# A change to a kernel

A Trainium2 kernel in raw Bass. Each change is traced through the code before it is run; then its result is given, and at the end why.

## The inputs

The reference program's inputs, by name, type and shape:

~~~text
L0_attn_x: float32 [4, 1024, 128]
L0_attn_ema_out: float32 [128]
L0_attn_logit_decay: float32 []
L0_attn_log_tau: float32 []
L0_attn_log_blend: float32 []
L0_attn_logit_blend_seq: float32 []
L0_ffn_router_W: float32 [128, 8]
L0_ffn_router_b: float32 [8]
L0_ffn_W1: float32 [8, 128, 512]
L0_ffn_b1: float32 [8, 512]
L0_ffn_W2: float32 [8, 512, 128]
L0_ffn_b2: float32 [8, 128]
L0_c: float32 [4, 128]
L0_wmod: float32 [128, 768]
~~~

## The kernel

This version passes the check below. Parts that the changes do not touch are left out, as marked.

~~~python
import concourse.bass as bass
from concourse import mybir
from contextlib import ExitStack
f32, bf16, i32 = mybir.dt.float32, mybir.dt.bfloat16, mybir.dt.int32
ALU = mybir.AluOpType
ACT = mybir.ActivationFunctionType
AX = mybir.AxisListType
B, T, D = 4, 1024, 128
P = 128
NT = T // P
H = NT // 2
HALVES = 2 * B
GROUPS = [((2 * b, 2 * b + 1), 2 * b + 3) for b in range(B - 1)] + [((HALVES - 2,), HALVES), ((HALVES - 1,), HALVES + 1)]
RING = 6
E, F = 8, 512
FC = F // P
TOKENS = B * T
TILES = (TOKENS + E * (P - 1)) // P
REGION = TOKENS + P
DUMMY = TILES - TOKENS // P
H2, X1, GG, TOK = 0, D, 2 * D, 3 * D
ROW = 3 * D + 4
LN_EPS = 1e-5
GELU_A = 0.044715
GELU_C = 0.7978845608028654
MASKED = -4.0
SLOTS = 6
WINDOWS, WINDOW = TILES // SLOTS + 1, SLOTS + 2
SA, CA, GA, SB, CB, GB = range(6)
MOD_PARTS = ((0, 2), (2, 6))
WARM = 10
CONSTS = 13
def wait_for(eng, sem, value):
    if not (isinstance(value, int) and value <= 0):
        eng.wait_ge(sem, value)
def build(nc, x_d, ema_d, decay_d, tau_d, blend_d, seq_d, rw_d, rb_d, w1_d, b1_d, w2_d, b2_d, c_d, wmod_d, out_d):
    ctx = ExitStack()
    with ctx:
        def sb(name, shape, dt=f32):
            return ctx.enter_context(nc.sbuf_tensor(name, shape, dt))
        def sem(name):
            return ctx.enter_context(nc.semaphore(name))
        rows_d = nc.dram_tensor("expert_rows", [E * REGION + DUMMY * P, ROW], f32, kind="Internal").ap()
# ... lines 44 to 48 left out
        ones_h = sb("ones_h", [P, P], bf16)
# ... lines 50 to 52 left out
        exp_base = sb("exp_base", [P, NT, E])
        row128 = sb("row128", [1, E, TOKENS // P])
        upto = sb("upto", [1, E, E])
        tile_no = sb("tile_no", [1, WINDOWS * WINDOW])
        tok_no = sb("tok_no", [P, B * NT], i32)
        pad_row = sb("pad_row", [P, ROW])
        w1 = sb("w1", [P, E * F])
# ... lines 60 to 96 left out
        on = sb("on", [P, NT, D])
# ... lines 98 to 117 left out
        top = sb("top", [P, NT])
# ... lines 119 to 122 left out
        hot_sum = sb("hot_sum", [P, E], bf16)
# ... lines 124 to 127 left out
        cnt = sb("cnt", [1, E])
        cmp1 = sb("cmp1", [1, E, TOKENS // P])
        ntile = sb("ntile", [1, E])
        cum = sb("cum", [1, E, E])
        tend = sb("tend", [1, E])
        past = sb("past", [1, WINDOWS * WINDOW, E])
        past_n = sb("past_n", [1, WINDOWS * WINDOW, E])
        ek = sb("ek", [1, WINDOWS * WINDOW])
        skipped = sb("skipped", [1, WINDOWS * WINDOW])
        rk = sb("rk", [1, WINDOWS * WINDOW])
        rk2 = sb("rk2", [1, WINDOWS * WINDOW])
        tile_exp = sb("tile_exp", [1, WINDOWS * WINDOW], i32)
        tile_row = sb("tile_row", [1, WINDOWS * WINDOW], i32)
        pad_at = sb("pad_at", [1, E], i32)
        tb = [sb(f"tb{s}", [P, ROW]) for s in range(SLOTS)]
        ob = [sb(f"ob{s}", [P, D]) for s in range(SLOTS)]
        tok = [sb(f"tok{s}", [P, 1], i32) for s in range(SLOTS)]
# ... lines 145 to 150 left out
        banks = ctx.enter_context(nc.psum_tensor("banks", [P, 8, 512], f32))
# ... lines 152 to 155 left out
        p_ema = banks[:, 6, 0:H]
        p_logit = banks[:, 7, 0:NT * E].rearrange("p (t e) -> p t e", e=E)
        p_rank = banks[:, 7, NT * E:2 * NT * E].rearrange("p (t e) -> p t e", e=E)
        p_count = banks[:, 7, 0:E]
        p_b1 = banks[:, 7, 2 * NT * E:2 * NT * E + E * FC]
        p_h2T = [banks[:, a, 0:P] for a in (0, 1)]
        p_hid = [banks[:, a, :] for a in (2, 3)]
        p_y = [banks[:, a, 0:D] for a in (6, 7)]
        names = """ld_c ld_wmod ld_small ld_ema ld_w1 ld_w2 ld_b ld_b1 dummy_out pads_out b1_T b1_ok
            pool_own consts ema_sq ema_ss ema_cl ema_rn ema_n c_T c_exp c_sil mod_raw mod4_ok mod_ps mod_sb
            scal_e scal_ok dve_prep
            bn1 mv1_d var1_d pw1 nb1 xn1_d hm1_d h1_d sq_d wg_d th_d out2_d og_d ss_d ssc_d pwn on_d
            tr1 onT_d ema_d2 sim_d mx_d mx0_d fam1_d fam_d nov_d gate_d x1_d bn2 mv2_d var2_d pw2 nb2 xn2_d hm2_d h2_d
            tr2 h2T_d rt_d lg_d lmax_d lz_d lexp_d lsum_d top_d cand_d cmin_d hot_d rank_d hotn_d hots_d pl_d pl2_d posf_d pos_d
            gg_d cnt_d tab_own table_d
            t_h2T t_h2s t_w1s t_hid t_hidb t_hidr t_y t_y1 t_y2 t_fin put_turn""".split()
        S = {n: sem(n) for n in names}
        ld_xa = [sem(f"ld_xa{i}") for i in range(2)]
        ld_xr = [sem(f"ld_xr{i}") for i in range(2)]
        rows_out = [sem(f"rows_out{i}") for i in range(RING)]
        loaded = [sem(f"loaded{s}") for s in range(SLOTS)]
        stored = [sem(f"stored{s}") for s in range(SLOTS)]
        block = ctx.enter_context(nc.Block())
        def mod(u, which):
            return mods[:, u // 2, which:which + 1, :].to_broadcast([P, H, D])
        def mods_of(eng, u):
            eng.wait_ge(S["mod_sb"], 2 * (u // 2) + 2)
        def half(buf, u):
            a = H * (u % 2)
# ... lines 185 to 189 left out
        def run_at(u, work):
            if 0 <= u < HALVES:
                work(u)
        def router_at(m, work):
            for g, (units, at) in enumerate(GROUPS):
                if at == m:
                    work(g)
# ... lines 197 to 200 left out
        def tile_at(i, j, d):
            q = 2 + j - d
            return 6 * i + q, q % SLOTS, i + q // SLOTS
        def steps(eng, step, table=None):
            def window(i):
                if table is None:
                    return None
                at = table[0:1, i * WINDOW:i * WINDOW + WINDOW] if isinstance(i, int) else \
                    table[0:1, bass.ds(i * WINDOW, WINDOW)]
                _, values = nc.values_load_multi_w_load_instructions(
                    at, engines=[eng.engine], min_val=0, max_val=E - 1,
                    skip_runtime_bounds_check_because="the table is clamped to the experts on chip")
                return values
            first = window(0)
            for j in range(4, SLOTS):
                step(-1, j, lambda d: first[2 + j - d - SLOTS])
            for j in range(SLOTS):
                step(0, j, lambda d: first[2 + j - d])
            with eng.Fori(1, (TILES - 3) // SLOTS) as i:
                now = window(i)
                for j in range(SLOTS):
                    step(i, j, lambda d: now[2 + j - d])
            last = window((TILES - 3) // SLOTS)
            for j in range(3):
                step((TILES - 3) // SLOTS, j, lambda d: last[2 + j - d])
        def lives(i, j, d):
            n = tile_at(i, j, d)[0]
            return not isinstance(n, int) or 0 <= n < TILES
        @block.sync
        def _(sp):
            sp.dma_start(c4[:, :], c_d).then_inc(S["ld_c"], 16)
            def load_xa(u):
                if u >= 2:
                    sp.wait_ge(S["xn1_d"], u - 1)
                sp.dma_start(half(xa, u), half_x(u)).then_inc(ld_xa[u % 2], 16)
            def load_xr(u):
                if u >= 2:
                    sp.wait_ge(S["x1_d"], u - 1)
                sp.dma_start(half(xr, u), half_x(u)).then_inc(ld_xr[u % 2], 16)
            load_xa(0)
            sp.dma_start(wmod[:, :], wmod_d).then_inc(S["ld_wmod"], 16)
            load_xa(1)
            load_xr(0)
            load_xr(1)
            sp.wait_ge(S["consts"], CONSTS)
            sp.dma_start(rows_d[E * REGION:E * REGION + DUMMY * P, :].rearrange("(j p) c -> p j c", p=P),
                         pad_row[:, :].unsqueeze(1).to_broadcast([P, DUMMY, ROW])).then_inc(S["dummy_out"], 16)
            load_xa(2)
            load_xa(3)
            for u in range(2, HALVES):
                if u + 2 < HALVES:
                    load_xa(u + 2)
                load_xr(u)
            def rows_of(i):
                at = tile_row[0:1, i * WINDOW:i * WINDOW + WINDOW] if isinstance(i, int) else \
                    tile_row[0:1, bass.ds(i * WINDOW, WINDOW)]
                _, values = nc.values_load_multi_w_load_instructions(
                    at, engines=[sp.engine], min_val=0, max_val=E * REGION + (DUMMY - 1) * P,
                    skip_runtime_bounds_check_because="a tile's rows lie in a region whatever the counts are")
                return values
            sp.wait_ge(S["table_d"], 1)
            _, pads = nc.values_load_multi_w_load_instructions(
                pad_at[0:1, :], engines=[sp.engine], min_val=0, max_val=E * REGION - P,
                skip_runtime_bounds_check_because="an expert has at most all tokens")
            for e in range(E):
                sp.dma_start(rows_d[bass.ds(pads[e], P), :], pad_row[:, :]).then_inc(S["pads_out"], 16)
            at = rows_of(0)
            for n, q in enumerate(rows_out):
                sp.wait_ge(q, 16 * H * len(range(n, HALVES, RING)))
            sp.wait_ge(S["pads_out"], 16 * E)
            sp.wait_ge(S["dummy_out"], 16)
            def load(i, slot, at):
                if not isinstance(i, int) or i > 0:
                    sp.wait_ge(S["t_fin"], (i - 1) * SLOTS + slot + 1)
                sp.dma_start(tb[slot][:, :], rows_d[bass.ds(at[slot], P), :]).then_inc(loaded[slot], 16)
            for slot in range(SLOTS):
                load(0, slot, at)
            with sp.Fori(1, TILES // SLOTS) as i:
                at = rows_of(i)
                for slot in range(SLOTS):
                    load(i, slot, at)
            at = rows_of(TILES // SLOTS)
            for slot in range(TILES % SLOTS):
                load(TILES // SLOTS, slot, at)
            for slot in range(SLOTS):
                sp.wait_ge(stored[slot], 16 * ((TILES - 1 - slot) // SLOTS + 1))
        @block.gpsimd
        def _(pool):
            own = [0]
            def chain(ins):
                own[0] += 1
                ins.then_inc(S["pool_own"], 1)
                pool.wait_ge(S["pool_own"], own[0])
            def const(ins):
                ins.then_inc(S["consts"], 1)
            chain(pool.memset(ident[:, :], 0.0))
# ... lines 297 to 322 left out
            const(pool.iota(exp_less8[:, :, :], [[0, NT], [1, E]], **{**big, "base": -E}))
            const(pool.iota(exp_base[:, :, :], [[0, NT], [REGION, E]], **big))
            const(pool.iota(row128[:, :, :], [[0, E], [P, TOKENS // P]], **big))
            const(pool.iota(tile_no[:, :], [[SLOTS, WINDOWS], [1, WINDOW]], **big))
            const(pool.iota(tok_no[:, :], [[P, B * NT]], base=0, channel_multiplier=1))
            def pow_half(out, in_, done):
                pool.tensor_tensor(out, in_, minus_half[:, 0:in_.shape[1]], ALU.pow).then_inc(done, 1)
            def rstd1_of(u):
                pool.wait_ge(S["var1_d"], u + 1)
# ... lines 332 to 382 left out
            last_row = pool.snap(TOKENS - 1)
            def put(i, j, _):
                if not lives(i, j, 2):
                    return
                n, slot, rnd = tile_at(i, j, 2)
                pool.wait_ge(S["t_fin"], n + 1)
                pool.sem_inc(S["put_turn"], 1)
                pool.indirect_dma_start(out_rows, bass.IndirectOffsetOnAxis(ap=tok[slot][:, :], axis=0),
                                        ob[slot][:, :], None, bounds_check=last_row, oob_is_err=False)\
                    .then_inc(stored[slot], 16)
            steps(pool, put)
        @block.scalar
        def _(act):
            act.dma_start(ema[:, 0:1], ema_d.unsqueeze(1)).then_inc(S["ld_ema"], 16)
            act.wait_ge(S["c_T"], 1)
            act.activation(sil[:, 0, :], banks[:, 7, 0:B], ACT.Exp, scale=-1.0).then_inc(S["c_exp"], 1)
            act.dma_start(scal[:, 0:1], tau_d.unsqueeze(0).to_broadcast([P, 1])).then_inc(S["ld_small"], 16)
            act.dma_start(scal[:, 1:2], blend_d.unsqueeze(0).to_broadcast([P, 1])).then_inc(S["ld_small"], 16)
            act.dma_start(scal[:, 2:3], seq_d.unsqueeze(0).to_broadcast([P, 1])).then_inc(S["ld_small"], 16)
            act.dma_start(rw[:, :], rw_d).then_inc(S["ld_small"], 16)
            act.dma_start(b1_rows[:, :], b1_d.rearrange("e (c p) -> (e c) p", p=P)).then_inc(S["ld_b1"], 16)
            act.dma_start(rb[:, :], rb_d.unsqueeze(0).to_broadcast([P, E])).then_inc(S["ld_small"], 16)
            def normed(u, src, out, rstd, nbias, done):
                for t in range(H):
                    at = H * (u % 2) + t
# ... lines 408 to 413 left out
            def normed2(u):
                act.wait_ge(S["nb2"], u + 1)
                wait_for(act, S["hm2_d"], u - 1)
                normed(u, lambda t: rows_ring[u % RING][:, t, X1:X1 + D], xn2, rstd2, nbias2, S["xn2_d"])
# ... lines 418 to 446 left out
            def h2T_out(u):
                act.wait_ge(S["tr2"], u + 1)
                if u >= 2:
                    act.wait_ge(S["rt_d"], group_of(u - 2)[0] + 1)
                a = T // 2 * (u % 2)
                act.activation(h2T[:, a:a + T // 2], p_h2, ACT.Copy).then_inc(S["h2T_d"], 1)
            def router_exp(g):
                act.wait_ge(S["lz_d"], g + 1)
                n = tiles_of(g)
                act.activation(lexp[:, 0:n, :], lz[:, 0:n, :], ACT.Exp).then_inc(S["lexp_d"], 1)
            def row_gates(u):
                g, first = group_of(u)
                act.wait_ge(S["top_d"], g + 1)
                mods_of(act, u)
                src = mods[:, u // 2, GB, :]
                rows = rows_ring[u % RING]
                wait_for(act, rows_out[u % RING], 16 * H * (u // RING))
                for t in range(H):
                    act.activation(rows[:, t, GG:GG + D], src, ACT.Copy, scale=top[:, first + t:first + t + 1])
                toks = tok_no[:, u * H:u * H + H]
                act.activation(rows[:, :, TOK:TOK + 1].bitcast(i32).squeeze(2), toks, ACT.Copy).then_inc(S["gg_d"], 1)
# ... lines 468 to 478 left out
            for m in range(-1, HALVES):
# ... lines 480 to 497 left out
                if m == 0:
                    act.wait_ge(S["b1_T"], 1)
                    act.activation(b1[:, :], p_b1, ACT.Copy).then_inc(S["b1_ok"], 1)
                run_at(m + 1, onT_out)
                run_at(m + 2, square)
# ... lines 503 to 505 left out
                router_at(m, router_exp)
                if m % 2 == 1:
                    run_at(m - 3, row_gates)
            normed2(HALVES - 1)
            router_exp(len(GROUPS) - 2)
            row_gates(HALVES - 3)
            h2T_out(HALVES - 1)
            row_gates(HALVES - 2)
            router_exp(len(GROUPS) - 1)
            row_gates(HALVES - 1)
            act.wait_ge(S["table_d"], 1)
            act.wait_ge(S["ld_w1"], 16)
            def tile_step(i, j, expert):
                if lives(i, j, 0):
                    n, slot, _ = tile_at(i, j, 0)
                    wait_for(act, S["t_hid"], n - 1)
                    act.activation(w1s[slot % 2][:, :], w1[:, bass.ds(expert(0) * F, F)], ACT.Copy).then_inc(S["t_w1s"], 1)
                    act.wait_ge(S["t_h2T"], n + 1)
                    act.activation(h2s[slot % 2][:, :], p_h2T[slot % 2], ACT.Copy).then_inc(S["t_h2s"], 1)
                if lives(i, j, 1):
                    n, slot, _ = tile_at(i, j, 1)
                    act.wait_ge(S["t_hidb"], n + 1)
                    wait_for(act, S["t_y"], n - 1)
                    act.activation(hid[slot % 2][:, :], hidb[slot % 2][:, :], ACT.Relu).then_inc(S["t_hidr"], 1)
            steps(act, tile_step, tile_exp)
        @block.vector
        def _(dve):
            prep = [0]
            def chain(ins):
                prep[0] += 1
                ins.then_inc(S["dve_prep"], 1)
                dve.wait_ge(S["dve_prep"], prep[0])
# ... lines 538 to 587 left out
                dve.tensor_reduce(mx[:, at:at + 1], p_sim[t % 2][:, 0:(at + 1) * P], AX.X, ALU.max).then_inc(S["mx_d"], 1)
# ... lines 589 to 597 left out
                dve.scalar_tensor_tensor(half(fam, u), half(mx, u), w_seq, fam1[:, :], ALU.mult, ALU.add).then_inc(S["fam_d"], 1)
# ... lines 599 to 616 left out
            def bias2(u):
                dve.wait_ge(S["pw2"], u + 1)
                wait_for(dve, S["xn2_d"], u - 1)
                dve.scalar_tensor_tensor(half(nbias2, u), half(mv2, u)[:, :, 0], -1.0, half(rstd2, u), ALU.mult, ALU.mult)\
                   .then_inc(S["nb2"], 1)
            def scale2(u):
                dve.wait_ge(S["xn2_d"], u + 1)
                dve.wait_ge(S["mod_sb"], 2 * (u // 2) + 2)
                wait_for(dve, S["h2_d"], u - 1)
                dve.tensor_tensor(half(hm2, u), half(xn2, u), mod(u, CB), ALU.mult).then_inc(S["hm2_d"], 1)
            def router_a(g):
                n = tiles_of(g)
                dve.wait_ge(S["rt_d"], g + 1)
                dve.tensor_tensor(lg[:, 0:n, :], p_logit[:, 0:n, :], rb[:, :].unsqueeze(1).to_broadcast([P, n, E]), ALU.add)\
                   .then_inc(S["lg_d"], 1)
                dve.wait_ge(S["lg_d"], g + 1)
                dve.tensor_reduce(lmax[:, 0:n], lg[:, 0:n, :], AX.X, ALU.max).then_inc(S["lmax_d"], 1)
                dve.wait_ge(S["lmax_d"], g + 1)
                dve.tensor_tensor(lz[:, 0:n, :], lg[:, 0:n, :], of_value(lmax[:, 0:n], E), ALU.subtract).then_inc(S["lz_d"], 1)
                dve.wait_ge(S["lz_d"], g + 1)
                dve.scalar_tensor_tensor(cand[:, 0:n, :], lz[:, 0:n, :], 0.0, exp_less8[:, 0:n, :], ALU.is_equal, ALU.mult)\
                   .then_inc(S["cand_d"], 1)
                dve.wait_ge(S["cand_d"], g + 1)
                dve.tensor_reduce(cmin[:, 0:n], cand[:, 0:n, :], AX.X, ALU.min).then_inc(S["cmin_d"], 1)
                dve.wait_ge(S["cmin_d"], g + 1)
                dve.tensor_tensor(hot[:, 0:n, :], exp_less8[:, 0:n, :], of_value(cmin[:, 0:n], E), ALU.is_equal).then_inc(S["hot_d"], 1)
            def router_b(g):
                n = tiles_of(g)
                dve.wait_ge(S["lexp_d"], g + 1)
                dve.tensor_reduce(lsum[:, 0:n], lexp[:, 0:n, :], AX.X, ALU.add).then_inc(S["lsum_d"], 1)
                dve.wait_ge(S["lsum_d"], g + 1)
                wait_for(dve, S["gg_d"], GROUPS[g][0][0])
                dve.reciprocal(top[:, 0:n], lsum[:, 0:n]).then_inc(S["top_d"], 1)
# ... lines 650 to 652 left out
                dve.tensor_tensor(placed[:, 0:n, :], p_rank[:, 0:n, :], exp_base[:, 0:n, :], ALU.add).then_inc(S["pl_d"], 1)
# ... lines 654 to 657 left out
                dve.tensor_tensor(hot_sum[:, :], hot_sum[:, :], hot_new[:, :], ALU.add).then_inc(S["hots_d"], 1)
# ... lines 659 to 686 left out
            dve.wait_ge(S["ema_ss"], 1)
            dve.tensor_scalar(ema[:, 2:3], banks[:, 6, 0:1], 1e-24, None, ALU.max).then_inc(S["ema_cl"], 1)
            dve.wait_ge(S["scal_e"], 2)
            chain(dve.tensor_scalar(scal2[:, 4:5], scal2[:, 0:1], -1.0, None, ALU.mult))
            chain(dve.tensor_scalar(scal[:, 1:3], scal2[:, 1:3], 1.0, None, ALU.add))
            chain(dve.reciprocal(scal2[:, 5:7], scal[:, 1:3]))
            dve.tensor_scalar(scal[:, 1:3], scal2[:, 5:7], -1.0, 1.0, ALU.mult, ALU.add).then_inc(S["scal_ok"], 1)
            dve.wait_ge(S["ema_rn"], 1)
            dve.tensor_tensor(ema[:, 1:2], ema[:, 0:1], ema[:, 3:4], ALU.mult).then_inc(S["ema_n"], 1)
            alpha, w_seq, not_alpha, not_w = scal2[:, 5:6], scal2[:, 6:7], scal[:, 1:2], scal[:, 2:3]
            dve.wait_ge(S["scal_ok"], 1)
            dve.wait_ge(S["consts"], CONSTS)
            chain(dve.tensor_scalar(tile_no[:, :], tile_no[:, :], float(TILES - 1), None, ALU.min))
            for m in range(-1, HALVES):
                run_at(m, lambda u: nearest(u, 0))
                router_at(m - 1, place)
# ... lines 703 to 716 left out
                run_at(m, stats2)
                run_at(m + 3, stats1)
                router_at(m, router_b)
            router_at(HALVES - 1, place)
            bias2(HALVES - 1)
            router_a(len(GROUPS) - 2)
            scale2(HALVES - 1)
            router_b(len(GROUPS) - 2)
            place(len(GROUPS) - 2)
            router_a(len(GROUPS) - 1)
            router_b(len(GROUPS) - 1)
            place(len(GROUPS) - 1)
            own = [0]
            def tab(ins):
                own[0] += 1
                ins.then_inc(S["tab_own"], 1)
                dve.wait_ge(S["tab_own"], own[0])
            dve.wait_ge(S["cnt_d"], 1)
            tab(dve.tensor_copy(cnt[:, :], p_count[0:1, :]))
            tab(dve.tensor_tensor(cmp1[:, :, :], cnt[:, :].unsqueeze(2).to_broadcast([1, E, TOKENS // P]), row128[:, :, :], ALU.is_gt))
            tab(dve.tensor_reduce(ntile[:, :], cmp1[:, :, :], AX.X, ALU.add))
            tab(dve.tensor_tensor(cum[:, :, :], upto[:, :, :], ntile[:, :].unsqueeze(1).to_broadcast([1, E, E]), ALU.mult))
            tab(dve.tensor_reduce(tend[:, :], cum[:, :, :], AX.X, ALU.add))
            tab(dve.tensor_tensor(past[:, :, :], tile_no[:, :].unsqueeze(2).to_broadcast([1, WINDOWS * WINDOW, E]),
                                  tend[:, :].unsqueeze(1).to_broadcast([1, WINDOWS * WINDOW, E]), ALU.is_ge))
            tab(dve.tensor_reduce(ek[:, :], past[:, :, :], AX.X, ALU.add))
            tab(dve.tensor_tensor(past_n[:, :, :], past[:, :, :], ntile[:, :].unsqueeze(1).to_broadcast([1, WINDOWS * WINDOW, E]), ALU.mult))
            tab(dve.tensor_reduce(skipped[:, :], past_n[:, :, :], AX.X, ALU.add))
            tab(dve.tensor_tensor(rk[:, :], tile_no[:, :], skipped[:, :], ALU.subtract))
            tab(dve.tensor_scalar(rk2[:, :], rk[:, :], float(P), None, ALU.mult))
            tab(dve.scalar_tensor_tensor(tile_row[:, :], ek[:, :], float(REGION), rk2[:, :], ALU.mult, ALU.add))
            tab(dve.tensor_scalar(tile_exp[:, :], ek[:, :], float(E - 1), None, ALU.min))
            dve.tensor_tensor(pad_at[:, :], cnt[:, :], exp_base[0:1, 0, :], ALU.add).then_inc(S["table_d"], 1)
            dve.wait_ge(S["table_d"], 1)
            dve.wait_ge(S["ld_b"], 16)
            dve.wait_ge(S["b1_ok"], 1)
            def tile_step(i, j, expert):
                if lives(i, j, 1):
                    n, slot, _ = tile_at(i, j, 1)
                    dve.wait_ge(S["t_hid"], n + 1)
                    wait_for(dve, S["t_hidr"], n - 1)
                    bias = b1[:, bass.ds(expert(1) * FC, FC)].unsqueeze(2).to_broadcast([P, FC, P])
                    dve.tensor_tensor(hidb[slot % 2][:, :].rearrange("p (c n) -> p c n", c=FC),
                                      p_hid[slot % 2].rearrange("p (c n) -> p c n", c=FC), bias, ALU.add)\
                       .then_inc(S["t_hidb"], 1)
                if lives(i, j, 2):
                    n, slot, rnd = tile_at(i, j, 2)
                    dve.wait_ge(S["t_y"], n + 1)
                    dve.tensor_tensor(y1[:, :], p_y[slot % 2], b2[:, bass.ds(expert(2) * D, D)], ALU.add).then_inc(S["t_y1"], 1)
                    wait_for(dve, stored[slot], rnd * 16)
                    dve.tensor_copy(tok[slot][:, :], tb[slot][:, TOK:TOK + 1].bitcast(i32))
                    dve.wait_ge(S["t_y1"], n + 1)
                    dve.tensor_tensor(y2[:, :], y1[:, :], tb[slot][:, GG:GG + D], ALU.mult).then_inc(S["t_y2"], 1)
                    dve.wait_ge(S["t_y2"], n + 1)
                    dve.tensor_tensor(ob[slot][:, :], y2[:, :], tb[slot][:, X1:X1 + D], ALU.add).then_inc(S["t_fin"], 1)
            steps(dve, tile_step, tile_exp)
        @block.tensor
        def _(pe):
            pe.wait_ge(S["consts"], 1)
            pe.wait_ge(S["ld_c"], 16)
            pe.transpose(banks[:, 7, 0:B], c4[:, :], ident[0:B, 0:B]).then_inc(S["c_T"], 1)
            pe.wait_ge(S["c_sil"], 1)
            pe.wait_ge(S["ld_wmod"], 16)
            pe.matmul(p_mod4[:, 0:512], sil[:, 3, :], wmod[:, 0:512], start=True, stop=True)
            pe.matmul(p_mod4[:, 512:6 * D], sil[:, 3, :], wmod[:, 512:6 * D], start=True, stop=True).then_inc(S["mod_raw"], 1)
            def spread(b, part):
                first, last = MOD_PARTS[part]
                pe.matmul(p_sim[(b + 1) % 2][:, 512 * part:512 * part + (last - first) * D], pick[:, b, :],
                          mod4[:, first:last, :].rearrange("b a d -> b (a d)"), start=True, stop=True).then_inc(S["mod_ps"], 1)
            pe.wait_ge(S["consts"], 3)
            pe.wait_ge(S["mod4_ok"], 1)
# ... lines 788 to 811 left out
            def turn_h2(u):
                pe.wait_ge(S["h2_d"], u + 1)
                wait_for(pe, S["h2T_d"], u)
                for t in range(H):
                    ins = pe.transpose(p_h2[:, t * P:(t + 1) * P], rows_ring[u % RING][:, t, H2:H2 + D], ident[:, :])
                ins.then_inc(S["tr2"], 1)
# ... lines 818 to 835 left out
            def ema_sims(u):
                wait_for(pe, S["fam_d"], u)
                a = T // 2 * (u % 2)
                for t in range(H):
# ... lines 840 to 842 left out
            def router(g):
                wait_for(pe, S["pl_d"], g)
                if g == 0:
                    pe.wait_ge(S["b1_ok"], 1)
                for n, u in enumerate(GROUPS[g][0]):
                    pe.wait_ge(S["h2T_d"], u + 1)
                    for t in range(H):
                        at = H * (u % 2) + t
                        ins = pe.matmul(p_logit[:, H * n + t, :], h2T[:, at * P:(at + 1) * P], rw[:, :], start=True, stop=True)
                ins.then_inc(S["rt_d"], 1)
            def rank(g):
                pe.wait_ge(S["hot_d"], g + 1)
                wait_for(pe, S["hots_d"], g)
                n = tiles_of(g)
                pe.matmul(p_rank[:, 0:n, :], before_h[:, :], hot[:, 0:n, :], start=True, stop=False)
                for t in range(n - 1):
                    pe.matmul(p_rank[:, t + 1:n, :], ones_h[:, :], hot[:, t:t + 1, :].to_broadcast([P, n - 1 - t, E]),
                              start=False, stop=False)
                pe.matmul(p_rank[:, 0:n, :], ones_h[:, :], hot_sum[:, :].unsqueeze(1).to_broadcast([P, n, E]),
                          start=False, stop=True).then_inc(S["rank_d"], 1)
            for m in range(-1, HALVES):
                run_at(m, sims)
                run_at(m, ema_sims)
                router_at(m, router)
                run_at(m, keep_warm)
                run_at(m + 1, turn_on)
                run_at(m - 1, turn_h2)
                router_at(m, rank)
            router(len(GROUPS) - 2)
            rank(len(GROUPS) - 2)
            turn_h2(HALVES - 1)
            router(len(GROUPS) - 1)
            rank(len(GROUPS) - 1)
            pe.wait_ge(S["pl_d"], len(GROUPS))
            pe.wait_ge(S["hots_d"], len(GROUPS))
            pe.matmul(p_count, ones_h[:, :], hot_sum[:, :], start=True, stop=True).then_inc(S["cnt_d"], 1)
            pe.wait_ge(S["table_d"], 1)
            pe.wait_ge(S["ld_w1"], 16)
            pe.wait_ge(S["ld_w2"], 16)
            def tile_step(i, j, expert):
                if lives(i, j, 0):
                    n, slot, rnd = tile_at(i, j, 0)
                    pe.wait_ge(loaded[slot], (rnd + 1) * 16)
                    wait_for(pe, S["t_h2s"], n - 1)
                    pe.transpose(p_h2T[slot % 2], tb[slot][:, H2:H2 + D], ident[:, :]).then_inc(S["t_h2T"], 1)
                if lives(i, j, 1):
                    n, slot, _ = tile_at(i, j, 1)
# ... lines 890 to 901 left out
                        ins = pe.matmul(p_y[slot % 2], hid[slot % 2][:, c * P:(c + 1) * P],
                                        w2[:, bass.ds(expert(2) * (FC * D) + c * D, D)], start=(c == 0), stop=(c == FC - 1))
                    ins.then_inc(S["t_y"], 1)
            steps(pe, tile_step, tile_exp)
_INS = ["L0_attn_x", "L0_attn_ema_out", "L0_attn_logit_decay", "L0_attn_log_tau", "L0_attn_log_blend",
        "L0_attn_logit_blend_seq", "L0_ffn_router_W", "L0_ffn_router_b", "L0_ffn_W1", "L0_ffn_b1", "L0_ffn_W2",
        "L0_ffn_b2", "L0_c", "L0_wmod"]
def kernel(**inputs):
# ... lines 910 to 914 left out
    for name in _INS:
# ... lines 916 to 918 left out
        args.append(nc.dram_tensor(f"in_{name}", a.shape, mybir.dt.from_np(a.dtype), kind="ExternalInput").ap())
    args.append(nc.dram_tensor("out_x", (B, T, D), f32, kind="ExternalOutput").ap())
# ... lines 921 to 923 left out
~~~

## The check

Each version is built for the chip and then run in the instruction-level simulator with its race detector on. The run must end, and the outputs must be finite and agree with the reference within bounds. A version can fail by a data race, a semaphore race, a deadlock, NaN or inf, wrong values, a read of memory that it has not written, or a refusal by the build. The simulator fills memory that was never written with NaN and refuses most reads of bytes that still belong to an earlier tile.

## Change 1, to the kernel above

~~~diff
--- before.py
+++ after.py
@@ -26,10 +26,13 @@
 MASKED = -4.0
 SLOTS = 6
 WINDOWS, WINDOW = TILES // SLOTS + 1, SLOTS + 2
+EARLY = (TOKENS // 2 - E * (P - 1)) // P
+LATE = (WINDOWS - 1) * WINDOW
+assert EARLY == WINDOW
 SA, CA, GA, SB, CB, GB = range(6)
 MOD_PARTS = ((0, 2), (2, 6))
 WARM = 10
-CONSTS = 13
+CONSTS = 15
 def wait_for(eng, sem, value):
     if not (isinstance(value, int) and value <= 0):
         eng.wait_ge(sem, value)
@@ -53,7 +56,8 @@
         exp_base = sb("exp_base", [P, NT, E])
         row128 = sb("row128", [1, E, TOKENS // P])
         upto = sb("upto", [1, E, E])
-        tile_no = sb("tile_no", [1, WINDOWS * WINDOW])
+        early_no = sb("early_no", [1, EARLY])
+        tile_no = sb("tile_no", [1, LATE])
         tok_no = sb("tok_no", [P, B * NT], i32)
         pad_row = sb("pad_row", [P, ROW])
         w1 = sb("w1", [P, E * F])
@@ -130,14 +134,30 @@
         ntile = sb("ntile", [1, E])
         cum = sb("cum", [1, E, E])
         tend = sb("tend", [1, E])
-        past = sb("past", [1, WINDOWS * WINDOW, E])
-        past_n = sb("past_n", [1, WINDOWS * WINDOW, E])
-        ek = sb("ek", [1, WINDOWS * WINDOW])
-        skipped = sb("skipped", [1, WINDOWS * WINDOW])
-        rk = sb("rk", [1, WINDOWS * WINDOW])
-        rk2 = sb("rk2", [1, WINDOWS * WINDOW])
+        past = sb("past", [1, LATE, E])
+        past_n = sb("past_n", [1, LATE, E])
+        ek = sb("ek", [1, LATE])
+        skipped = sb("skipped", [1, LATE])
+        rk = sb("rk", [1, LATE])
+        rk2 = sb("rk2", [1, LATE])
         tile_exp = sb("tile_exp", [1, WINDOWS * WINDOW], i32)
         tile_row = sb("tile_row", [1, WINDOWS * WINDOW], i32)
+        left = sb("left", [1, E])
+        beside = sb("beside", [1, E])
+        cnt0 = sb("cnt0", [1, E])
+        cmp0 = sb("cmp0", [1, E, TOKENS // 2 // P])
+        full = sb("full", [1, E])
+        cum0 = sb("cum0", [1, E, E])
+        fend = sb("fend", [1, E])
+        past0 = sb("past0", [1, EARLY, E])
+        past0_n = sb("past0_n", [1, EARLY, E])
+        ek0 = sb("ek0", [1, EARLY])
+        skipped0 = sb("skipped0", [1, EARLY])
+        rk0 = sb("rk0", [1, EARLY])
+        rk02 = sb("rk02", [1, EARLY])
+        room = sb("room", [1, E])
+        room2 = sb("room2", [1, E])
+        done = sb("done", [1, E + 1])
         pad_at = sb("pad_at", [1, E], i32)
         tb = [sb(f"tb{s}", [P, ROW]) for s in range(SLOTS)]
         ob = [sb(f"ob{s}", [P, D]) for s in range(SLOTS)]
@@ -156,18 +176,18 @@
         p_ema = banks[:, 6, 0:H]
         p_logit = banks[:, 7, 0:NT * E].rearrange("p (t e) -> p t e", e=E)
         p_rank = banks[:, 7, NT * E:2 * NT * E].rearrange("p (t e) -> p t e", e=E)
-        p_count = banks[:, 7, 0:E]
+        p_count = banks[:, 7, 3 * NT * E:3 * NT * E + E]
         p_b1 = banks[:, 7, 2 * NT * E:2 * NT * E + E * FC]
-        p_h2T = [banks[:, a, 0:P] for a in (0, 1)]
+        p_h2T = [banks[:, a, 0:P] for a in (0, 6)]
         p_hid = [banks[:, a, :] for a in (2, 3)]
-        p_y = [banks[:, a, 0:D] for a in (6, 7)]
+        p_y = [banks[:, a, 0:D] for a in (4, 5)]
         names = """ld_c ld_wmod ld_small ld_ema ld_w1 ld_w2 ld_b ld_b1 dummy_out pads_out b1_T b1_ok
             pool_own consts ema_sq ema_ss ema_cl ema_rn ema_n c_T c_exp c_sil mod_raw mod4_ok mod_ps mod_sb
             scal_e scal_ok dve_prep
             bn1 mv1_d var1_d pw1 nb1 xn1_d hm1_d h1_d sq_d wg_d th_d out2_d og_d ss_d ssc_d pwn on_d
             tr1 onT_d ema_d2 sim_d mx_d mx0_d fam1_d fam_d nov_d gate_d x1_d bn2 mv2_d var2_d pw2 nb2 xn2_d hm2_d h2_d
             tr2 h2T_d rt_d lg_d lmax_d lz_d lexp_d lsum_d top_d cand_d cmin_d hot_d rank_d hotn_d hots_d pl_d pl2_d posf_d pos_d
-            gg_d cnt_d tab_own table_d
+            gg_d cnt0_d cnt0_ok tab0_own table0_d cnt_d tab_own table_d
             t_h2T t_h2s t_w1s t_hid t_hidb t_hidr t_y t_y1 t_y2 t_fin put_turn""".split()
         S = {n: sem(n) for n in names}
         ld_xa = [sem(f"ld_xa{i}") for i in range(2)]
@@ -201,26 +221,25 @@
         def tile_at(i, j, d):
             q = 2 + j - d
             return 6 * i + q, q % SLOTS, i + q // SLOTS
-        def steps(eng, step, table=None):
-            def window(i):
-                if table is None:
-                    return None
-                at = table[0:1, i * WINDOW:i * WINDOW + WINDOW] if isinstance(i, int) else \
-                    table[0:1, bass.ds(i * WINDOW, WINDOW)]
-                _, values = nc.values_load_multi_w_load_instructions(
-                    at, engines=[eng.engine], min_val=0, max_val=E - 1,
-                    skip_runtime_bounds_check_because="the table is clamped to the experts on chip")
-                return values
-            first = window(0)
-            for j in range(4, SLOTS):
-                step(-1, j, lambda d: first[2 + j - d - SLOTS])
-            for j in range(SLOTS):
-                step(0, j, lambda d: first[2 + j - d])
+        def window(eng, table, i):
+            at = table[0:1, i * WINDOW:i * WINDOW + WINDOW] if isinstance(i, int) else \
+                table[0:1, bass.ds(i * WINDOW, WINDOW)]
+            top = E - 1 if table is tile_exp else E * REGION + (DUMMY - 1) * P
+            _, values = nc.values_load_multi_w_load_instructions(
+                at, engines=[eng.engine], min_val=0, max_val=top,
+                skip_runtime_bounds_check_because="the table is made on chip within these bounds whatever the counts are")
+            return values
+        def early_steps(eng, step):
+            eng.wait_ge(S["table0_d"], 1)
+            first = window(eng, tile_exp, 0)
+            return lambda s: step((s - 2) // SLOTS, (s - 2) % SLOTS, lambda d: first[s - d])
+        def late_steps(eng, step):
+            eng.wait_ge(S["table_d"], 1)
             with eng.Fori(1, (TILES - 3) // SLOTS) as i:
-                now = window(i)
+                now = window(eng, tile_exp, i)
                 for j in range(SLOTS):
                     step(i, j, lambda d: now[2 + j - d])
-            last = window((TILES - 3) // SLOTS)
+            last = window(eng, tile_exp, (TILES - 3) // SLOTS)
             for j in range(3):
                 step((TILES - 3) // SLOTS, j, lambda d: last[2 + j - d])
         def lives(i, j, d):
@@ -251,35 +270,36 @@
                 if u + 2 < HALVES:
                     load_xa(u + 2)
                 load_xr(u)
-            def rows_of(i):
-                at = tile_row[0:1, i * WINDOW:i * WINDOW + WINDOW] if isinstance(i, int) else \
-                    tile_row[0:1, bass.ds(i * WINDOW, WINDOW)]
-                _, values = nc.values_load_multi_w_load_instructions(
-                    at, engines=[sp.engine], min_val=0, max_val=E * REGION + (DUMMY - 1) * P,
-                    skip_runtime_bounds_check_because="a tile's rows lie in a region whatever the counts are")
-                return values
+            def load(i, slot, at):
+                if not isinstance(i, int) or i > 0:
+                    sp.wait_ge(S["t_fin"], (i - 1) * SLOTS + slot + 1)
+                sp.dma_start(tb[slot][:, :], rows_d[bass.ds(at[slot], P), :]).then_inc(loaded[slot], 16)
+            sp.wait_ge(S["table0_d"], 1)
+            at = window(sp, tile_row, 0)
+            for u in range(HALVES // 2):
+                sp.wait_ge(rows_out[u % RING], 16 * H)
+            for slot in range(SLOTS):
+                load(0, slot, at)
+            for slot in range(EARLY - SLOTS):
+                load(1, slot, at[SLOTS:])
             sp.wait_ge(S["table_d"], 1)
             _, pads = nc.values_load_multi_w_load_instructions(
                 pad_at[0:1, :], engines=[sp.engine], min_val=0, max_val=E * REGION - P,
                 skip_runtime_bounds_check_because="an expert has at most all tokens")
             for e in range(E):
                 sp.dma_start(rows_d[bass.ds(pads[e], P), :], pad_row[:, :]).then_inc(S["pads_out"], 16)
-            at = rows_of(0)
+            at = window(sp, tile_row, 1)
             for n, q in enumerate(rows_out):
                 sp.wait_ge(q, 16 * H * len(range(n, HALVES, RING)))
             sp.wait_ge(S["pads_out"], 16 * E)
             sp.wait_ge(S["dummy_out"], 16)
-            def load(i, slot, at):
-                if not isinstance(i, int) or i > 0:
-                    sp.wait_ge(S["t_fin"], (i - 1) * SLOTS + slot + 1)
-                sp.dma_start(tb[slot][:, :], rows_d[bass.ds(at[slot], P), :]).then_inc(loaded[slot], 16)
-            for slot in range(SLOTS):
-                load(0, slot, at)
-            with sp.Fori(1, TILES // SLOTS) as i:
-                at = rows_of(i)
+            for slot in range(EARLY - SLOTS, SLOTS):
+                load(1, slot, at)
+            with sp.Fori(2, TILES // SLOTS) as i:
+                at = window(sp, tile_row, i)
                 for slot in range(SLOTS):
                     load(i, slot, at)
-            at = rows_of(TILES // SLOTS)
+            at = window(sp, tile_row, TILES // SLOTS)
             for slot in range(TILES % SLOTS):
                 load(TILES // SLOTS, slot, at)
             for slot in range(SLOTS):
@@ -323,7 +343,9 @@
             const(pool.iota(exp_less8[:, :, :], [[0, NT], [1, E]], **{**big, "base": -E}))
             const(pool.iota(exp_base[:, :, :], [[0, NT], [REGION, E]], **big))
             const(pool.iota(row128[:, :, :], [[0, E], [P, TOKENS // P]], **big))
-            const(pool.iota(tile_no[:, :], [[SLOTS, WINDOWS], [1, WINDOW]], **big))
+            const(pool.iota(early_no[:, :], [[1, EARLY]], **big))
+            const(pool.iota(tile_no[:, :], [[SLOTS, WINDOWS - 1], [1, WINDOW]], **{**big, "base": SLOTS - EARLY}))
+            const(pool.memset(done[:, E:E + 1], 0.0))
             const(pool.iota(tok_no[:, :], [[P, B * NT]], base=0, channel_multiplier=1))
             def pow_half(out, in_, done):
                 pool.tensor_tensor(out, in_, minus_half[:, 0:in_.shape[1]], ALU.pow).then_inc(done, 1)
@@ -390,7 +412,13 @@
                 pool.indirect_dma_start(out_rows, bass.IndirectOffsetOnAxis(ap=tok[slot][:, :], axis=0),
                                         ob[slot][:, :], None, bounds_check=last_row, oob_is_err=False)\
                     .then_inc(stored[slot], 16)
-            steps(pool, put)
+            for n in range(SLOTS):
+                put(0, n, None)
+            with pool.Fori(1, (TILES - 3) // SLOTS) as i:
+                for j in range(SLOTS):
+                    put(i, j, None)
+            for j in range(3):
+                put((TILES - 3) // SLOTS, j, None)
         @block.scalar
         def _(act):
             act.dma_start(ema[:, 0:1], ema_d.unsqueeze(1)).then_inc(S["ld_ema"], 16)
@@ -506,15 +534,6 @@
                 router_at(m, router_exp)
                 if m % 2 == 1:
                     run_at(m - 3, row_gates)
-            normed2(HALVES - 1)
-            router_exp(len(GROUPS) - 2)
-            row_gates(HALVES - 3)
-            h2T_out(HALVES - 1)
-            row_gates(HALVES - 2)
-            router_exp(len(GROUPS) - 1)
-            row_gates(HALVES - 1)
-            act.wait_ge(S["table_d"], 1)
-            act.wait_ge(S["ld_w1"], 16)
             def tile_step(i, j, expert):
                 if lives(i, j, 0):
                     n, slot, _ = tile_at(i, j, 0)
@@ -527,7 +546,22 @@
                     act.wait_ge(S["t_hidb"], n + 1)
                     wait_for(act, S["t_y"], n - 1)
                     act.activation(hid[slot % 2][:, :], hidb[slot % 2][:, :], ACT.Relu).then_inc(S["t_hidr"], 1)
-            steps(act, tile_step, tile_exp)
+            normed2(HALVES - 1)
+            act.wait_ge(S["ld_w1"], 16)
+            early = early_steps(act, tile_step)
+            early(0)
+            router_exp(len(GROUPS) - 2)
+            early(1)
+            early(2)
+            row_gates(HALVES - 3)
+            h2T_out(HALVES - 1)
+            row_gates(HALVES - 2)
+            early(3)
+            router_exp(len(GROUPS) - 1)
+            row_gates(HALVES - 1)
+            for n in range(4, EARLY):
+                early(n)
+            late_steps(act, tile_step)
         @block.vector
         def _(dve):
             prep = [0]
@@ -696,7 +730,34 @@
             alpha, w_seq, not_alpha, not_w = scal2[:, 5:6], scal2[:, 6:7], scal[:, 1:2], scal[:, 2:3]
             dve.wait_ge(S["scal_ok"], 1)
             dve.wait_ge(S["consts"], CONSTS)
-            chain(dve.tensor_scalar(tile_no[:, :], tile_no[:, :], float(TILES - 1), None, ALU.min))
+            chain(dve.tensor_scalar(tile_no[:, :], tile_no[:, :], float(TILES - 1 - EARLY), None, ALU.min))
+            own0 = [0]
+            def tab0(ins):
+                own0[0] += 1
+                ins.then_inc(S["tab0_own"], 1)
+                dve.wait_ge(S["tab0_own"], own0[0])
+            def early_table():
+                dve.wait_ge(S["cnt0_d"], 1)
+                dve.tensor_copy(cnt0[:, :], p_count[0:1, :]).then_inc(S["cnt0_ok"], 1)
+                dve.wait_ge(S["cnt0_ok"], 1)
+                tab0(dve.tensor_tensor(cmp0[:, :, :], cnt0[:, :].unsqueeze(2).to_broadcast([1, E, TOKENS // 2 // P]),
+                                       row128[:, :, 1:TOKENS // 2 // P + 1], ALU.is_ge))
+                tab0(dve.tensor_reduce(full[:, :], cmp0[:, :, :], AX.X, ALU.add))
+                tab0(dve.tensor_tensor(cum0[:, :, :], upto[:, :, :], full[:, :].unsqueeze(1).to_broadcast([1, E, E]), ALU.mult))
+                tab0(dve.tensor_reduce(fend[:, :], cum0[:, :, :], AX.X, ALU.add))
+                dve.tensor_tensor(room[:, :], fend[:, :], full[:, :], ALU.subtract)
+                tab0(dve.tensor_tensor(past0[:, :, :], early_no[:, :].unsqueeze(2).to_broadcast([1, EARLY, E]),
+                                       fend[:, :].unsqueeze(1).to_broadcast([1, EARLY, E]), ALU.is_ge))
+                dve.tensor_scalar(room2[:, :], room[:, :], -1.0, float(EARLY), ALU.mult, ALU.add)
+                dve.tensor_reduce(ek0[:, :], past0[:, :, :], AX.X, ALU.add)
+                tab0(dve.tensor_tensor(past0_n[:, :, :], past0[:, :, :], full[:, :].unsqueeze(1).to_broadcast([1, EARLY, E]), ALU.mult))
+                dve.scalar_tensor_tensor(done[:, 0:E], room2[:, :], 0.0, full[:, :], ALU.max, ALU.min)
+                tab0(dve.tensor_reduce(skipped0[:, :], past0_n[:, :, :], AX.X, ALU.add))
+                tab0(dve.tensor_tensor(rk0[:, :], early_no[:, :], skipped0[:, :], ALU.subtract))
+                dve.tensor_scalar(tile_exp[:, 0:EARLY], ek0[:, :], float(E - 1), None, ALU.min)
+                tab0(dve.tensor_scalar(rk02[:, :], rk0[:, :], float(P), None, ALU.mult))
+                dve.scalar_tensor_tensor(tile_row[:, 0:EARLY], ek0[:, :], float(REGION), rk02[:, :], ALU.mult, ALU.add)\
+                   .then_inc(S["table0_d"], 1)
             for m in range(-1, HALVES):
                 run_at(m, lambda u: nearest(u, 0))
                 router_at(m - 1, place)
@@ -717,39 +778,36 @@
                 run_at(m, stats2)
                 run_at(m + 3, stats1)
                 router_at(m, router_b)
+                if m == HALVES - 2:
+                    early_table()
             router_at(HALVES - 1, place)
-            bias2(HALVES - 1)
-            router_a(len(GROUPS) - 2)
-            scale2(HALVES - 1)
-            router_b(len(GROUPS) - 2)
-            place(len(GROUPS) - 2)
-            router_a(len(GROUPS) - 1)
-            router_b(len(GROUPS) - 1)
-            place(len(GROUPS) - 1)
             own = [0]
             def tab(ins):
                 own[0] += 1
                 ins.then_inc(S["tab_own"], 1)
                 dve.wait_ge(S["tab_own"], own[0])
-            dve.wait_ge(S["cnt_d"], 1)
-            tab(dve.tensor_copy(cnt[:, :], p_count[0:1, :]))
-            tab(dve.tensor_tensor(cmp1[:, :, :], cnt[:, :].unsqueeze(2).to_broadcast([1, E, TOKENS // P]), row128[:, :, :], ALU.is_gt))
-            tab(dve.tensor_reduce(ntile[:, :], cmp1[:, :, :], AX.X, ALU.add))
-            tab(dve.tensor_tensor(cum[:, :, :], upto[:, :, :], ntile[:, :].unsqueeze(1).to_broadcast([1, E, E]), ALU.mult))
-            tab(dve.tensor_reduce(tend[:, :], cum[:, :, :], AX.X, ALU.add))
-            tab(dve.tensor_tensor(past[:, :, :], tile_no[:, :].unsqueeze(2).to_broadcast([1, WINDOWS * WINDOW, E]),
-                                  tend[:, :].unsqueeze(1).to_broadcast([1, WINDOWS * WINDOW, E]), ALU.is_ge))
-            tab(dve.tensor_reduce(ek[:, :], past[:, :, :], AX.X, ALU.add))
-            tab(dve.tensor_tensor(past_n[:, :, :], past[:, :, :], ntile[:, :].unsqueeze(1).to_broadcast([1, WINDOWS * WINDOW, E]), ALU.mult))
-            tab(dve.tensor_reduce(skipped[:, :], past_n[:, :, :], AX.X, ALU.add))
-            tab(dve.tensor_tensor(rk[:, :], tile_no[:, :], skipped[:, :], ALU.subtract))
-            tab(dve.tensor_scalar(rk2[:, :], rk[:, :], float(P), None, ALU.mult))
-            tab(dve.scalar_tensor_tensor(tile_row[:, :], ek[:, :], float(REGION), rk2[:, :], ALU.mult, ALU.add))
-            tab(dve.tensor_scalar(tile_exp[:, :], ek[:, :], float(E - 1), None, ALU.min))
-            dve.tensor_tensor(pad_at[:, :], cnt[:, :], exp_base[0:1, 0, :], ALU.add).then_inc(S["table_d"], 1)
-            dve.wait_ge(S["table_d"], 1)
-            dve.wait_ge(S["ld_b"], 16)
-            dve.wait_ge(S["b1_ok"], 1)
+            def table_a():
+                dve.wait_ge(S["cnt_d"], 1)
+                tab(dve.tensor_copy(cnt[:, :], p_count[0:1, :]))
+                tab(dve.tensor_tensor(cmp1[:, :, :], cnt[:, :].unsqueeze(2).to_broadcast([1, E, TOKENS // P]), row128[:, :, 0:TOKENS // P], ALU.is_gt))
+                tab(dve.tensor_reduce(ntile[:, :], cmp1[:, :, :], AX.X, ALU.add))
+                dve.tensor_tensor(beside[:, :], ntile[:, :], done[:, 1:E + 1], ALU.subtract)
+                tab(dve.tensor_tensor(left[:, :], ntile[:, :], done[:, 0:E], ALU.subtract))
+                tab(dve.tensor_tensor(cum[:, :, :], upto[:, :, :], left[:, :].unsqueeze(1).to_broadcast([1, E, E]), ALU.mult))
+                tab(dve.tensor_reduce(tend[:, :], cum[:, :, :], AX.X, ALU.add))
+            def table_b():
+                tab(dve.tensor_tensor(past[:, :, :], tile_no[:, :].unsqueeze(2).to_broadcast([1, LATE, E]),
+                                      tend[:, :].unsqueeze(1).to_broadcast([1, LATE, E]), ALU.is_ge))
+                tab(dve.tensor_reduce(ek[:, :], past[:, :, :], AX.X, ALU.add))
+                tab(dve.tensor_tensor(past_n[:, :, :], past[:, :, :], beside[:, :].unsqueeze(1).to_broadcast([1, LATE, E]), ALU.mult))
+                tab(dve.tensor_reduce(skipped[:, :], past_n[:, :, :], AX.X, ALU.add))
+                tab(dve.scalar_tensor_tensor(rk[:, :], tile_no[:, :], done[:, 0:1], skipped[:, :], ALU.add, ALU.subtract))
+                tab(dve.tensor_scalar(rk2[:, :], rk[:, :], float(P), None, ALU.mult))
+                tab(dve.scalar_tensor_tensor(tile_row[:, WINDOW:], ek[:, :], float(REGION), rk2[:, :], ALU.mult, ALU.add))
+                tab(dve.tensor_scalar(tile_exp[:, WINDOW:], ek[:, :], float(E - 1), None, ALU.min))
+                dve.tensor_copy(tile_exp[:, WINDOW:WINDOW + EARLY - SLOTS], tile_exp[:, SLOTS:EARLY])
+                dve.tensor_copy(tile_row[:, WINDOW:WINDOW + EARLY - SLOTS], tile_row[:, SLOTS:EARLY])
+                dve.tensor_tensor(pad_at[:, :], cnt[:, :], exp_base[0:1, 0, :], ALU.add).then_inc(S["table_d"], 1)
             def tile_step(i, j, expert):
                 if lives(i, j, 1):
                     n, slot, _ = tile_at(i, j, 1)
@@ -769,7 +827,28 @@
                     dve.tensor_tensor(y2[:, :], y1[:, :], tb[slot][:, GG:GG + D], ALU.mult).then_inc(S["t_y2"], 1)
                     dve.wait_ge(S["t_y2"], n + 1)
                     dve.tensor_tensor(ob[slot][:, :], y2[:, :], tb[slot][:, X1:X1 + D], ALU.add).then_inc(S["t_fin"], 1)
-            steps(dve, tile_step, tile_exp)
+            bias2(HALVES - 1)
+            router_a(len(GROUPS) - 2)
+            dve.wait_ge(S["ld_b"], 16)
+            dve.wait_ge(S["b1_ok"], 1)
+            early = early_steps(dve, tile_step)
+            early(0)
+            scale2(HALVES - 1)
+            router_b(len(GROUPS) - 2)
+            place(len(GROUPS) - 2)
+            early(1)
+            early(2)
+            early(3)
+            router_a(len(GROUPS) - 1)
+            router_b(len(GROUPS) - 1)
+            place(len(GROUPS) - 1)
+            early(4)
+            table_a()
+            early(5)
+            table_b()
+            early(6)
+            early(7)
+            late_steps(dve, tile_step)
         @block.tensor
         def _(pe):
             pe.wait_ge(S["consts"], 1)
@@ -844,6 +923,8 @@
                 wait_for(pe, S["pl_d"], g)
                 if g == 0:
                     pe.wait_ge(S["b1_ok"], 1)
+                if g == 2:
+                    pe.wait_ge(S["cnt0_ok"], 1)
                 for n, u in enumerate(GROUPS[g][0]):
                     pe.wait_ge(S["h2T_d"], u + 1)
                     for t in range(H):
@@ -864,21 +945,14 @@
                 run_at(m, sims)
                 run_at(m, ema_sims)
                 router_at(m, router)
+                if m == HALVES - 2:
+                    pe.wait_ge(S["pl_d"], 2)
+                    pe.wait_ge(S["hots_d"], 2)
+                    pe.matmul(p_count, ones_h[:, :], hot_sum[:, :], start=True, stop=True).then_inc(S["cnt0_d"], 1)
                 run_at(m, keep_warm)
                 run_at(m + 1, turn_on)
                 run_at(m - 1, turn_h2)
                 router_at(m, rank)
-            router(len(GROUPS) - 2)
-            rank(len(GROUPS) - 2)
-            turn_h2(HALVES - 1)
-            router(len(GROUPS) - 1)
-            rank(len(GROUPS) - 1)
-            pe.wait_ge(S["pl_d"], len(GROUPS))
-            pe.wait_ge(S["hots_d"], len(GROUPS))
-            pe.matmul(p_count, ones_h[:, :], hot_sum[:, :], start=True, stop=True).then_inc(S["cnt_d"], 1)
-            pe.wait_ge(S["table_d"], 1)
-            pe.wait_ge(S["ld_w1"], 16)
-            pe.wait_ge(S["ld_w2"], 16)
             def tile_step(i, j, expert):
                 if lives(i, j, 0):
                     n, slot, rnd = tile_at(i, j, 0)
@@ -902,7 +976,28 @@
                         ins = pe.matmul(p_y[slot % 2], hid[slot % 2][:, c * P:(c + 1) * P],
                                         w2[:, bass.ds(expert(2) * (FC * D) + c * D, D)], start=(c == 0), stop=(c == FC - 1))
                     ins.then_inc(S["t_y"], 1)
-            steps(pe, tile_step, tile_exp)
+            router(len(GROUPS) - 2)
+            pe.wait_ge(S["mx_d"], H * HALVES)
+            pe.wait_ge(S["fam_d"], HALVES)
+            pe.wait_ge(S["onT_d"], HALVES)
+            pe.wait_ge(S["ld_w1"], 16)
+            pe.wait_ge(S["ld_w2"], 16)
+            early = early_steps(pe, tile_step)
+            early(0)
+            rank(len(GROUPS) - 2)
+            early(1)
+            early(2)
+            turn_h2(HALVES - 1)
+            router(len(GROUPS) - 1)
+            early(3)
+            rank(len(GROUPS) - 1)
+            early(4)
+            pe.wait_ge(S["pl_d"], len(GROUPS))
+            pe.wait_ge(S["hots_d"], len(GROUPS))
+            pe.matmul(p_count, ones_h[:, :], hot_sum[:, :], start=True, stop=True).then_inc(S["cnt_d"], 1)
+            for n in range(5, EARLY):
+                early(n)
+            late_steps(pe, tile_step)
 _INS = ["L0_attn_x", "L0_attn_ema_out", "L0_attn_logit_decay", "L0_attn_log_tau", "L0_attn_log_blend",
         "L0_attn_logit_blend_seq", "L0_ffn_router_W", "L0_ffn_router_b", "L0_ffn_W1", "L0_ffn_b1", "L0_ffn_W2",
         "L0_ffn_b2", "L0_c", "L0_wmod"]
~~~

### Trace

1. The diff, in its order.
- Constants: `EARLY`, `LATE`, an assert; `CONSTS` goes from 13 to 15.
- SBUF: `early_no` is new; `tile_no`, `past`, `ek` and their like are resized to `LATE`; a set of small one-partition buffers is added (`left` to `done`).
- PSUM: `p_count` moves within bank 7; `p_h2T` goes to banks 0 and 6; `p_y` to banks 4 and 5.
- Semaphores: `cnt0_d`, `cnt0_ok`, `tab0_own`, `table0_d`.
- `steps` is split into `window`, `early_steps` and `late_steps`.
- SP: tiles 0 to 7 are loaded after `table0_d`; pads and the rest after `table_d`.
- Pool: two more constants; the put loop is written out.
- ACT, DVE, PE: the tails interleave `early(0)` to `early(7)` with the last router groups. DVE gains `early_table`, `table_a`, `table_b`; PE gains a first `p_count` matmul at m = 6.

2. Numbers. TOKENS = 4096, so TILES = 5112 // 128 = 39, WINDOWS = 7, WINDOW = 8, DUMMY = 7. EARLY = (2048 - 1016) // 128 = 8, so the assert holds. LATE = 48. The constant count: one iota for `tile_no` stays, while `early_no` and the memset of `done[:, E:E + 1]` are added, so 13 + 2 = 15.

3. Are the late numbers right? `tile_no` starts at 6 - 8 = -2 and element (w - 1, c) is 6(w - 1) + c - 2, which is tile 6w + c less 8. In window 1 the first two are -2 and -1, and the copies from `tile_exp[:, SLOTS:EARLY]` and from `tile_row` replace them. The last window reaches 35, clamped to 30 = TILES - 1 - EARLY. This closes.

4. Is the late row right? `beside[e]` = ntile[e] - done[e+1]. With ek experts passed, `rk` = k + done[0] - sum(ntile below ek) + done[1..ek], which is k - sum(left below ek) + done[ek]. For ek = 8 the term is `done[E]` = 0. Total left is at least 32 - 8 = 24, so a dummy index is at most 6, inside 7. This closes.

5. Are eight full tiles certain from the first half? Eight experts leave at most 8 * 127 = 1016 of 2048 tokens over; the remaining 1032 make at least 9 full tiles. `row128[:, :, 1:17]` with `is_ge` counts the floor. `done` is min(max(8 - prefix, 0), full). This closes.

6. Is there a stale read in `early_table`? The Trainium skill says that the pipeline flush does not make a same-engine read after write safe, and that a semaphore does. `room` has no increment, but the next `tab0` (past0) waits for a later instruction on the strict FIFO VectorE queue before `room2` reads it. `room2` and `ek0` are followed by `tab0` on `past0_n`; `done` is followed by `tab0` on `skipped0`. `rk02` is awaited before `tile_row`. In `table_a`, `beside` is followed by `tab` on `left`. Each reader has a wait before it.

7. First `p_count` matmul. At m = 6 PE waits `pl_d` 2 and `hots_d` 2. Group 1 is `((2, 3), 5)`, ranked at m = 5; DVE places it at m = 6 through `router_at(m - 1, place)`. The columns are 192 to 199, past `p_b1` at 128 to 159. `router(2)` waits `cnt0_ok`, so `p_logit` is not rewritten in bank 7 during the copy. Which bank `keep_warm` writes is left out.

8. Banks of the tail. PE waits `mx_d` 32, `fam_d` 8 and `onT_d` 8 before `early(0)`. Step s handles tile s for the transpose, s - 1 for the hidden layer, s - 2 for the output. `p_y[1]` in bank 5 is first written at `early(3)`, after `router(4)` has waited `h2T_d` 8; `p_y[0]` in bank 4 at `early(2)`, before `turn_h2(7)`. The banks of `p_h2` and the transposed `on` are in left-out lines, so this stays open.

9. SP loads. `rows_out[u % RING]` at 16 * 4 = 64 for units 0 to 3: queue 0 also serves unit 6, but `row_gates(6)` waits `rows_out[0]` at 64 before refilling that ring buffer, so unit 6 cannot supply those increments. Tiles 6 and 7 wait `t_fin` 1 and 2, the finish of tiles 0 and 1 in the same slots.

10. The interleaving is traced next, engine by engine, in issue order.
- DVE: `bias2(7)`, `router_a(3)`, `early(0)`, `scale2(7)`, `router_b(3)`, `place(3)`, `early(1)`.
- ACT: `normed2(7)`, `early(0)`, `router_exp(3)`, `early(1)`, `early(2)`, `row_gates(5)`.
- PE: `router(3)`, `early(0)`, `rank(3)`, `early(1)`, `early(2)`, `turn_h2(7)`.

11. Step 0. ACT fills `w1s[0]`, waits `t_h2T` 1 from PE `early(0)`, and writes `h2s[0]`. On DVE, `early(0)` has only tiles -1 and -2, which `lives` rejects. ACT then does `router_exp(3)`, with `lz_d` 4 from `router_a(3)`, giving `lexp_d` 4. All of this proceeds.

12. DVE `router_b(3)`: after `lexp_d` 4 and `lsum_d` 4 it meets `wait_for(dve, S["gg_d"], GROUPS[g][0][0])`. GROUPS is ((0,1),3), ((2,3),5), ((4,5),7), ((6,),8), ((7,),9), so the value for g = 3 is 6. How many increments of `gg_d` exist by then? `row_gates` gives one, on the `toks` activation, per unit. The in-loop call `run_at(m - 3, row_gates)` at odd m covers units 0, 2, 4. Units 1 and 3 must come from left-out lines. Units 5, 6, 7 are called in the tail, so at most five precede it; the sixth is `row_gates(HALVES - 3)`, unit 5. The wait holds the rewrite of `top` until units 4 and 5 have read group 2's `top`.

13. Can ACT reach `row_gates(5)`? It must first finish `early(1)`. There s = 1 gives i = -1, j = 5. For d = 1, q = 2 + 5 - 1 = 6 and n = -6 + 6 = 0, so the tile lives and ACT executes `act.wait_ge(S["t_hidb"], n + 1)`, value 1. The only producer of `t_hidb` is DVE's `tile_step` with d = 1, and tile 0 is reached in DVE `early(1)`. That call is issued after `router_b(3)` and `place(3)`.

14. Could something break the cycle? DVE waits for `gg_d` 6, which ACT issues after its `early(1)`; ACT waits for `t_hidb` 1, which DVE issues after `router_b(3)`. PE can supply `t_hid` 1 for tile 0, but only DVE can increment `t_hidb`. Each engine takes its waits in its own order, so neither passes. In the version before, ACT had `router_exp(3)` followed at once by `row_gates(5)`, and no tile step stood between.

15. Remaining places. Pool's puts need `t_fin` 1, SP waits at `t_fin` 1 for tile 6, and PE `router(4)` needs `pl_d` 4, which `place(3)` would give. All stall behind the same pair.

16. Weighing: the arithmetic and the chained DVE waits close, and the bank layout is partly unseen. The cycle between DVE at `gg_d` >= 6 and ACT at `t_hidb` >= 1 depends on no data and no timing, so it is met on every schedule. The forecast is a deadlock at DVE's `router_b(3)` and ACT's `early(1)`.

Verdict before the run: it deadlocks (chance of passing: 3 in 100).

### Result

The version deadlocked.

~~~text
DeadlockException: Deadlock detected!
simulate(): machine quiescent with 12 timeline(s) still parked — deadlock:
  Core 0: ACT waits for DVE, DVE waits for ACT.
  The program has branches, so an instruction said to be still to come may never run.
  Core 0: ACT is stuck at I-1134 (Activation, kernel.py:548): t_hidb (Sem196) is 0 and must be >= 1. DVE I-2215 (TensorTensor, kernel.py:817) would add 1, but comes 9 instructions after I-2200, where DVE is stuck; 14 more instructions would add to it.
  Core 0: DVE is stuck at I-2200 (Reciprocal, kernel.py:683): gg_d (Sem184) is 5 and must be >= 6. ACT I-1153 (Activation, kernel.py:495) would add 1, but comes 10 instructions after I-1134, where ACT is stuck; 2 more instructions would add to it.
  Core 0: PL is stuck at I-635 (EventSemaphore, just before kernel.py:383): gg_d (Sem184) is 5 and must be >= 6. ACT I-1153 (Activation, kernel.py:495) would add 
~~~

## Trying a fix

Steps 12 to 14 found it: the message's `gg_d` at 5, wanting 6, is DVE's reciprocal in `router_b(3)`; its `t_hidb` at 0, wanting 1, is ACT's `early(1)`, which stands before `row_gates(5)`. PL's cut line also wants `gg_d` 6. The repair moves `row_gates(5)` forward.

~~~diff
--- before.py
+++ after.py
@@ -552,7 +552,7 @@
             early(0)
             router_exp(len(GROUPS) - 2)
+            row_gates(HALVES - 3)
             early(1)
             early(2)
-            row_gates(HALVES - 3)
             h2T_out(HALVES - 1)
             row_gates(HALVES - 2)
~~~

`row_gates(5)` needs `top_d` 3, which DVE gives in its loop, so `gg_d` reaches 6 and DVE passes `router_b(3)` and `place(3)` to `early(1)`. `gg_d` 7 for `router_b(4)` comes from `row_gates(6)`, whose preceding steps 1 and 2 DVE has issued earlier. No count changes. The risk is a second fault hidden so far: a race in the unseen banks or row stores, or wrong values in the late tables, though their arithmetic closes. Chance of passing: 86 in 100.

The patched version passed the check.

The run confirms that with `row_gates(HALVES - 3)` ahead of `early(1)` the check ends with right values; the patched version was not run on a chip. The patch cures the fault, dropping no wait. The early steps on DVE and PE stay where change 1 put them; ACT only gives up starting steps 1 and 2 before unit 5's gates. The printed tail needs no second move: `row_gates(6)` stands before `early(3)` and `row_gates(7)` before `early(4)`.

## Why change 1 failed

The rule comes from the printed code: each engine takes its waits in issue order, so a producer must not be issued behind a wait that can only be met after its own consumer has passed the wait for that producer. Before the change every ACT call of `row_gates` came before the first tile step, so no wait for `t_hidb` could hold `gg_d` back.

A chip would hang too: the code's semaphore waits cannot be met, and the Trainium skill's page on debugging hangs names an unsatisfiable set of semaphore waits as a cause. Not run on a chip.

The trace in hindsight. Steps 12 to 14 decided it and hold. The count of at most five increments in step 12 agrees with the message. Step 12 took units 1 and 3 from left-out lines, step 7 left the bank of `keep_warm` open and step 8 the banks of `p_h2` and the transposed `on`; the result bears out the first, and the patched version, with the same bank layout, settles the other two for the simulator only. Step 15 placed Pool's stall at the puts through `t_fin`; the message shows Pool parked earlier, at `gg_d` 6.

To carry over. When tile steps are interleaved with earlier work on several in-order engines, list each engine's waits in issue order, buffer-reuse waits such as `gg_d` included. From each wait go to the increment that meets it, and from there to the waits issued ahead of that increment. No such chain, over two engines or more, may come back to the wait it began at. A producer may stand behind a wait on its consumer's engine when that engine gives the increment before the wait in question, as `row_gates(6)` does behind ACT's `early(1)` and `early(2)`.
